# FFN phases: double-buffered XN, per-hidden-block SG and H buffers, the x low-part work split between Pool and DVE, and the XT evacuation moved to ScalarE; the attention phase adapted to two XN buffers

A Trainium2 kernel in raw Bass, reviewed for correctness before it was run.

## The reference

~~~python
import numpy as np
import jax
import jax.numpy as jnp
def _softmax(x, axis=-1):
    return jax.nn.softmax(x, axis=axis)
def _gelu(x):
    return jax.nn.gelu(x, approximate=True)
def _silu(x):
    return jax.nn.silu(x)
def _sigmoid(x):
    return jax.nn.sigmoid(x)
def _layernorm(x, axis=-1, eps=1e-05):
    m = jnp.mean(x, axis=axis, keepdims=True)
    v = jnp.var(x, axis=axis, keepdims=True)
    return (x - m) / jnp.sqrt(v + eps)
def _scatter_add(tgt, idx, src, axis=0):
    return tgt.at[idx].add(src)
def _segment_sum(src, seg, n):
    return jax.ops.segment_sum(src, seg, n)
kernel_name = 'mk_macaron_d1_jaxref_r8_d968ab'
def setup_inputs(seed: int=0):
    np.random.seed(seed)
    _w = jnp.asarray
    def _L0_attn_setup():
        import jax, jax.numpy as jnp
        import numpy as np
        D_MODEL = 128
        N_HEADS = 4
        N_KV_HEADS = 2
        HEAD_DIM = D_MODEL // N_HEADS
        N_REP = N_HEADS // N_KV_HEADS
        EPS_RMS = 1e-06
        EPS_NORM = 1e-12
        def _rmsnorm(x, w):
            var = jnp.mean(jnp.square(x), axis=-1, keepdims=True)
            return x * jax.lax.rsqrt(var + EPS_RMS) * w
        def _l2norm(x):
            n = jnp.sqrt(jnp.sum(jnp.square(x), axis=-1, keepdims=True))
            return x / jnp.maximum(n, EPS_NORM)
        key = jax.random.key(seed)
        ks = jax.random.split(key, 8)
        B, L = (2, 512)
        s = 0.02
        return {'x': jax.random.normal(ks[0], (B, L, D_MODEL), dtype=jnp.float32), 'norm_w': jnp.ones((D_MODEL,), dtype=jnp.float32), 'Wq': jax.random.normal(ks[1], (D_MODEL, N_HEADS * HEAD_DIM), dtype=jnp.float32) * s, 'Wk': jax.random.normal(ks[2], (D_MODEL, N_KV_HEADS * HEAD_DIM), dtype=jnp.float32) * s, 'Wv': jax.random.normal(ks[3], (D_MODEL, N_KV_HEADS * HEAD_DIM), dtype=jnp.float32) * s, 'Wo': jax.random.normal(ks[4], (N_HEADS * HEAD_DIM, D_MODEL), dtype=jnp.float32) * s, 'gate': jnp.asarray(0.1, dtype=jnp.float32), 'log_temperature': jnp.asarray(np.log(10.0), dtype=jnp.float32)}
    _L0_attn_in = _L0_attn_setup()
    def _L0_ffn_setup():
        import jax, jax.numpy as jnp
        import numpy as np
        DIM = 128
        HIDDEN = 384
        SCALE = 1.0 / 127.0
        def _dequant(w_int, dtype):
            return w_int.astype(dtype) * jnp.asarray(SCALE, dtype)
        key = jax.random.key(seed)
        k_x, k_g, k_u, k_d = jax.random.split(key, 4)
        x = jax.random.normal(k_x, (4, 256, DIM), dtype=jnp.float32)
        w_gate = jax.random.randint(k_g, (HIDDEN, DIM), -127, 128, dtype=jnp.int32)
        w_up = jax.random.randint(k_u, (HIDDEN, DIM), -127, 128, dtype=jnp.int32)
        w_down = jax.random.randint(k_d, (DIM, HIDDEN), -127, 128, dtype=jnp.int32)
        return {'x': x, 'w_gate': w_gate, 'w_up': w_up, 'w_down': w_down}
    _L0_ffn_in = _L0_ffn_setup()
    _d = {'L0_attn_x': _L0_attn_in['x'], 'L0_attn_norm_w': _L0_attn_in['norm_w'], 'L0_attn_Wq': _L0_attn_in['Wq'], 'L0_attn_Wk': _L0_attn_in['Wk'], 'L0_attn_Wv': _L0_attn_in['Wv'], 'L0_attn_Wo': _L0_attn_in['Wo'], 'L0_attn_gate': _L0_attn_in['gate'], 'L0_attn_log_temperature': _L0_attn_in['log_temperature'], 'L0_ffn_w_gate': _L0_ffn_in['w_gate'], 'L0_ffn_w_up': _L0_ffn_in['w_up'], 'L0_ffn_w_down': _L0_ffn_in['w_down']}
    _x0 = _d['L0_attn_x']
    _d['L0_attn_x'] = jax.random.normal(jax.random.fold_in(jax.random.key(seed), 1), (8, 1024, 128), dtype=_x0.dtype)
    del _x0
    return _d
def reference(L0_attn_x, L0_attn_norm_w, L0_attn_Wq, L0_attn_Wk, L0_attn_Wv, L0_attn_Wo, L0_attn_gate, L0_attn_log_temperature, L0_ffn_w_gate, L0_ffn_w_up, L0_ffn_w_down):
    def _L0_attn_ref(x, norm_w, Wq, Wk, Wv, Wo, gate, log_temperature):
        import jax, jax.numpy as jnp
        import numpy as np
        D_MODEL = 128
        N_HEADS = 4
        N_KV_HEADS = 2
        HEAD_DIM = D_MODEL // N_HEADS
        N_REP = N_HEADS // N_KV_HEADS
        EPS_RMS = 1e-06
        EPS_NORM = 1e-12
        def _rmsnorm(x, w):
            var = jnp.mean(jnp.square(x), axis=-1, keepdims=True)
            return x * jax.lax.rsqrt(var + EPS_RMS) * w
        def _l2norm(x):
            n = jnp.sqrt(jnp.sum(jnp.square(x), axis=-1, keepdims=True))
            return x / jnp.maximum(n, EPS_NORM)
        B, L, D = x.shape
        h = _rmsnorm(x, norm_w)
        q = (h @ Wq).reshape(B, L, N_HEADS, HEAD_DIM).transpose(0, 2, 1, 3)
        k = (h @ Wk).reshape(B, L, N_KV_HEADS, HEAD_DIM).transpose(0, 2, 1, 3)
        v = (h @ Wv).reshape(B, L, N_KV_HEADS, HEAD_DIM).transpose(0, 2, 1, 3)
        if N_REP > 1:
            k = jnp.repeat(k, N_REP, axis=1)
            v = jnp.repeat(v, N_REP, axis=1)
        q = _l2norm(q)
        k = _l2norm(k)
        scale = jnp.exp(log_temperature)
        attn = jnp.einsum('bhqd,bhkd->bhqk', q, k) * scale
        causal = jnp.tril(jnp.ones((L, L), dtype=bool))
        attn = jnp.where(causal, attn, -jnp.inf)
        attn = jax.nn.softmax(attn, axis=-1)
        out = jnp.einsum('bhqk,bhkd->bhqd', attn, v).transpose(0, 2, 1, 3).reshape(B, L, D)
        out = out @ Wo
        return x + gate * out
    def _L0_ffn_ref(x, w_gate, w_up, w_down):
        import jax, jax.numpy as jnp
        import numpy as np
        DIM = 128
        HIDDEN = 384
        SCALE = 1.0 / 127.0
        def _dequant(w_int, dtype):
            return w_int.astype(dtype) * jnp.asarray(SCALE, dtype)
        wg = _dequant(w_gate, x.dtype)
        wu = _dequant(w_up, x.dtype)
        wd = _dequant(w_down, x.dtype)
        gate = jnp.einsum('bsd,hd->bsh', x, wg)
        up = jnp.einsum('bsd,hd->bsh', x, wu)
        h = jax.nn.silu(gate) * up
        return jnp.einsum('bsh,dh->bsd', h, wd)
    x = L0_attn_x
    x = x + 0.5 * _L0_ffn_ref(_layernorm(x, axis=-1), L0_ffn_w_gate, L0_ffn_w_up, L0_ffn_w_down)
    x = x + _L0_attn_ref(_layernorm(x, axis=-1), L0_attn_norm_w, L0_attn_Wq, L0_attn_Wk, L0_attn_Wv, L0_attn_Wo, L0_attn_gate, L0_attn_log_temperature)
    x = x + 0.5 * _L0_ffn_ref(_layernorm(x, axis=-1), L0_ffn_w_gate, L0_ffn_w_up, L0_ffn_w_down)
    return x
_drawn_inputs = setup_inputs
def setup_inputs(seed=0):
    import zlib
    import numpy as np
    out = dict(_drawn_inputs(seed))
    spreads = {'L0_attn_norm_w': (1.0, 0.6)}
    factors = {'L0_attn_Wq': 64.0, 'L0_attn_Wk': 64.0, 'L0_attn_Wv': 64.0, 'L0_attn_Wo': 64.0}
    for name, (base, spread) in spreads.items():
        noise = np.random.default_rng([zlib.crc32(name.encode()), seed]).standard_normal(out[name].shape)
        drawn = base * np.exp(spread * noise) if base else spread * noise
        out[name] = jnp.asarray(drawn.astype(out[name].dtype))
    for name, factor in factors.items():
        out[name] = (out[name] * factor).astype(out[name].dtype)
    return out
~~~

## The kernel before

This version passed the check below.

Parts that the change does not touch are left out, as marked.

~~~python
import concourse.bass as bass
from concourse import mybir
from contextlib import ExitStack
dt = mybir.dt
ALU = mybir.AluOpType
ACT = mybir.ActivationFunctionType
AXX = mybir.AxisListType.X
def macaron_kernel(nc, x, norm_w, wq, wk, wv, wo, gate, log_temp, w_gate, w_up, w_down, out):
    f32, f16, bf16, i32 = dt.float32, dt.float16, dt.bfloat16, dt.int32
    P = 128
    B, L, D = x.shape
    HID = w_gate.shape[0]
    NJ = HID // P
    DQ, DK = wq.shape[1], wk.shape[1]
    HD = 32
    NH, NKV = DQ // HD, DK // HD
    NQK = NH + NKV
    TPC = 4
    CH = TPC * P
    NT = B * L // P
    NC = NT // TPC
    TPB = L // P
    QCS = L // CH
    LN_EPS, RMS_EPS, L2_MIN = 1e-5, 1e-6, 1e-12
    QSCALE = 64.0
    MASKED = -3e38
    xt = x.rearrange("b l d -> (b l) d").rearrange("(t p) d -> p t d", p=P)
    ot = out.rearrange("b l d -> (b l) d").rearrange("(t p) d -> p t d", p=P)
    ctx = ExitStack()
    with ctx:
        def sb(name, shape, d=f32):
            return ctx.enter_context(nc.sbuf_tensor(name, shape, d))
        def sem(name):
            return ctx.enter_context(nc.semaphore(name))
        X = sb("X", [P, NT, D])
# ... lines 36 to 45 left out
        w_nat = sb("w_nat", [P, 2, 3 * NJ, P], f16)
        WT = sb("WT", [P, 2, 3 * NJ, P], f16)
        qkvo = sb("qkvo", [P, DQ + 2 * DK + D])
        QKVO = sb("QKVO", [P, 2, DQ + 2 * DK + D], f16)
        NQKV = DQ + 2 * DK
        normw = sb("normw", [P, 1])
        colmax = sb("colmax", [P, 4])
        m4 = sb("m4", [4, 4])
        pw = sb("pw", [P, 4])
        ipw = sb("ipw", [P, 4])
        lomax = sb("lomax", [P, 1])
        lo1 = sb("lo1", [1, 1])
        loflag = sb("loflag", [1, 1], i32)
        k_silu = sb("k_silu", [P, 1])
        k_isilu = sb("k_isilu", [P, 1])
        k_ffn = sb("k_ffn", [P, 1])
        k_lim = sb("k_lim", [P, 1])
        k_exp = sb("k_exp", [P, 1])
        k_wo = sb("k_wo", [P, 1])
        gate_t = sb("gate_t", [P, 1])
        lt_t = sb("lt_t", [P, 1])
        bns = sb("bns", [P, TPC, 6])
        MV = [sb(f"MV{i}", [P, TPC, 2]) for i in range(2)]
        RS = [sb(f"RS{i}", [P, TPC]) for i in range(2)]
        XN = sb("XN", [P, TPC, P])
        XS = [sb(f"XS{i}", [P, 2, TPC, P], f16) for i in range(2)]
        XT = [sb(f"XT{i}", [P, 2, CH], f16) for i in range(2)]
        SG = [sb(f"SG{i}", [P, CH]) for i in range(2)]
        H = [sb(f"H{i}", [P, CH]) for i in range(2)]
        HH = [sb(f"HH{i}", [P, NJ, CH], f16) for i in range(2)]
        HL = [sb(f"HL{i}", [P, NJ, CH], f16) for i in range(2)]
        rv = sb("rv", [P, TPC])
        RMS = sb("RMS", [P, TPC])
        A1 = sb("A1", [P, TPC])
        B1 = sb("B1", [P, TPC])
        SQ = sb("SQ", [P, TPC, NQK * HD])
        SS = [sb(f"SS{i}", [P, TPC, NQK]) for i in range(2)]
        R = [sb(f"R{i}", [P, TPC, NQK]) for i in range(2)]
        QN = sb("QN", [P, TPC, NQK, HD])
        ST = sb("ST", [P, TPC, NQK, 4, HD], f16)
        QT = [sb(f"QT{i}", [P, NH, L], f16) for i in range(2)]
        KT = [sb(f"KT{i}", [P, NKV, L], f16) for i in range(2)]
        V = [sb(f"V{i}", [P, TPB, NQKV]) for i in range(2)]
        PT = [sb(f"PT{i}", [P, NH, CH]) for i in range(2)]
        PVS = sb("PVS", [P, 2, CH])
        RD = sb("RD", [P, CH])
        bridge = sb("bridge", [P, 1])
        ON = sb("ON", [P, CH])
        OH = sb("OH", [P, CH], f16)
        OL = sb("OL", [P, CH], f16)
        bank = [ctx.enter_context(nc.psum_tensor(f"bank{i}", [P, 2, CH], f32)) for i in range(4)]
        GU = bank[0:2]
        XP = bank[2][:, 0, :].bitcast(f16).rearrange("p (s n) -> p s n", s=2)
        DN = [bank[3][:, i, :].rearrange("p (t d) -> p t d", t=TPC) for i in range(2)]
        SP_ = bank[0:2]
        PVD = bank[2][:, :, :]
        MB = [bank[3][:, i, :] for i in range(2)]
        s_xin = [sem(f"s_xin{i}") for i in range(2)]
        (s_w, s_wo_in, s_one, s_wready, s_wprep, s_wt, s_wpe, s_kact, s_const) = [sem("s_" + n) for n in (
            "w", "wo_in", "one", "wready", "wprep", "wt", "wpe", "kact", "const")]
        (s_stat, s_rstd, s_xn, s_xh, s_xl, s_xp, s_xt, s_gu, s_silu, s_h, s_hh, s_hl, s_dn,
         s_res, s_out) = [sem("s_" + n) for n in (
            "stat", "rstd", "xn", "xh", "xl", "xp", "xt", "gu", "silu", "h", "hh", "hl", "dn",
            "res", "out")]
        (a_stat, a_rstd, a_coef, a_xn, a_y, a_xh, a_xl, a_sq, a_ss, a_r, a_qn, a_hi, a_h2, a_lo, a_full,
         a_free, a_cp, a_s, a_exp, a_pv, a_pvc, a_rd, a_on, a_oh, a_ol) = [sem("a_" + n) for n in (
            "stat", "rstd", "coef", "xn", "y", "xh", "xl", "sq", "ss", "r", "qn", "hi", "h2", "lo",
            "full", "free", "cp", "s", "exp", "pv", "pvc", "rd", "on", "oh", "ol")]
        block = ctx.enter_context(nc.Block())
        def drive(eng, step, n, head, tail):
            for i in range(head):
                step(i, i)
            with eng.Fori(0, (n - head - tail) // 2) as it:
                for u in range(2):
                    step(head + u, it * 2 + (head + u))
            for i in range(n - tail, n):
                step(i, i)
        def tiles(c):
            return X[:, bass.ds(c * TPC, TPC), :] if not isinstance(c, int) else \
                X[:, c * TPC:(c + 1) * TPC, :]
        def tile(c, t):
            if isinstance(c, int):
                return X[:, c * TPC + t, :]
            return X[:, bass.ds(c * TPC + t, 1), :].rearrange("p t d -> p (t d)")
        def ffn_dve(e, ph):
            def stats(k, c):
                if ph == 0:
                    e.wait_ge(s_xin[k % 2], (c - k % 2) * 8 + 16)
                g = c + NC * ph
                if k >= 1 or ph:
                    e.wait_ge(s_stat, 2 * g)
                for t in range(TPC):
                    i = e.bn_stats(bns[:, t, :], tile(c, t))
                i.then_inc(s_stat, 1)
            def aggregate(k, c):
                for t in range(TPC):
                    i = e.bn_aggr(MV[k % 2][:, t, :], bns[:, t, :])
                i.then_inc(s_stat, 1)
            def normalise(k, c):
                g = c + NC * ph
                e.wait_ge(s_rstd, 2 * g + 2)
                if k >= 1 or ph:
                    e.wait_ge(s_xh, g)
                    e.wait_ge(s_xl, g)
                for t in range(TPC):
                    i = e.tensor_scalar(XN[:, t, :], tile(c, t), MV[k % 2][:, t, 0:1],
                                        RS[k % 2][:, t:t + 1], ALU.subtract, ALU.mult)
                i.then_inc(s_xn, 1)
            def xt_out(k, c):
                e.wait_ge(s_xp, c + NC * ph + 1)
                e.tensor_copy(XT[k % 2][:, :, :], XP).then_inc(s_xt, 1)
            def hidden(k, c, j):
                n = (c + NC * ph) * NJ + j
                q = (k * NJ + j) % 2
                e.wait_ge(s_silu, n + 1)
                if (k * NJ + j) >= 2 or ph:
                    e.wait_ge(s_hh, n - 1)
                    e.wait_ge(s_hl, n - 1)
                e.scalar_tensor_tensor(H[q][:, :], SG[q][:, :], k_isilu[:, 0:1], GU[q][:, 1, :],
                                       ALU.mult, ALU.mult).then_inc(s_h, 1)
            def residual(k, c):
                e.wait_ge(s_dn, c + NC * ph + 1)
                e.scalar_tensor_tensor(tiles(c), DN[k % 2], k_ffn[:, 0:1], tiles(c),
                                       ALU.mult, ALU.add).then_inc(s_res, 1)
            def step(k, c):
                if k >= 2:
                    residual(k - 2, c - 2)
                if k + 2 < NC:
                    normalise(k + 2, c + 2)
                hidden(k, c, 0)
                hidden(k, c, 1)
                if k + 3 < NC:
                    stats(k + 3, c + 3)
                if k + 1 < NC:
                    xt_out(k + 1, c + 1)
                if k + 3 < NC:
                    e.wait_ge(s_stat, 2 * (c + 3 + NC * ph) + 1)
                hidden(k, c, 2)
                if k + 3 < NC:
                    aggregate(k + 3, c + 3)
            for c in range(3):
                stats(c, c)
                e.wait_ge(s_stat, 2 * (c + NC * ph) + 1)
                aggregate(c, c)
                if c < 2:
                    normalise(c, c)
                if c == 0:
                    xt_out(0, 0)
            drive(e, step, NC, 3, 3)
            residual(NC - 2, NC - 2)
            residual(NC - 1, NC - 1)
        def ffn_pool(e, ph):
            def rstd(k, c):
                g = c + NC * ph
                e.wait_ge(s_stat, 2 * g + 2)
                if k >= 2 or ph:
                    e.wait_ge(s_xn, g - 1)
                e.tensor_tensor(RS[k % 2][:, :], MV[k % 2][:, :, 1], eps_ln[:, :], ALU.add)\
                    .then_inc(s_rstd, 1)
                e.wait_ge(s_rstd, 2 * g + 1)
                e.tensor_tensor(RS[k % 2][:, :], RS[k % 2][:, :], nhalf[:, 0:TPC], ALU.pow)\
                    .then_inc(s_rstd, 1)
            def x_lo(k, c):
                e.wait_ge(s_xh, c + NC * ph + 1)
                e.tensor_tensor(XS[k % 2][:, 1, :, :], XN[:, :, :], XS[k % 2][:, 0, :, :],
                                ALU.subtract).then_inc(s_xl, 1)
            def h_lo(k, c, j):
                n = (c + NC * ph) * NJ + j
                e.wait_ge(s_hh, n + 1)
                e.tensor_tensor(HL[k % 2][:, j, :], H[(k * NJ + j) % 2][:, :], HH[k % 2][:, j, :],
                                ALU.subtract).then_inc(s_hl, 1)
            def step(k, c):
                if k >= 1:
                    h_lo(k - 1, c - 1, 2)
                if k + 2 < NC:
                    x_lo(k + 2, c + 2)
                h_lo(k, c, 0)
                h_lo(k, c, 1)
                if k + 3 < NC:
                    rstd(k + 3, c + 3)
            for c in range(3):
                rstd(c, c)
                if c < 2:
                    x_lo(c, c)
            drive(e, step, NC, 3, 3)
            h_lo(NC - 1, NC - 1, 2)
        def ffn_act(e, ph):
            def x_hi(k, c):
                g = c + NC * ph
                e.wait_ge(s_xn, g + 1)
                if k >= 2 or ph:
                    e.wait_ge(s_xp, g - 1)
                e.activation(XS[k % 2][:, 0, :, :], XN[:, :, :], ACT.Copy).then_inc(s_xh, 1)
            def silu(k, c, j):
                n = (c + NC * ph) * NJ + j
                q = (k * NJ + j) % 2
                e.wait_ge(s_gu, n + 1)
                if k * NJ + j >= 2 or ph:
                    e.wait_ge(s_h, n - 1)
                e.activation(SG[q][:, :], GU[q][:, 0, :], ACT.Silu, scale=k_silu[:, 0:1])\
                    .then_inc(s_silu, 1)
            def h_hi(k, c, j):
                n = (c + NC * ph) * NJ + j
                e.wait_ge(s_h, n + 1)
                if j == 0 and (k >= 2 or ph):
                    e.wait_ge(s_dn, c + NC * ph - 1)
                e.activation(HH[k % 2][:, j, :], H[(k * NJ + j) % 2][:, :], ACT.Copy)\
                    .then_inc(s_hh, 1)
            def step(k, c):
                if k >= 1:
                    h_hi(k - 1, c - 1, 2)
                silu(k, c, 0)
                if k + 2 < NC:
                    x_hi(k + 2, c + 2)
                silu(k, c, 1)
                h_hi(k, c, 0)
                silu(k, c, 2)
                h_hi(k, c, 1)
            for c in range(2):
                x_hi(c, c)
            drive(e, step, NC, 3, 3)
            h_hi(NC - 1, NC - 1, 2)
        def ffn_pe(e, ph, low):
            def x_t(k, c):
                g = c + NC * ph
                e.wait_ge(s_xl, g + 1)
                if k >= 1 or ph:
                    e.wait_ge(s_xt, g)
                for part in range(2):
                    for t in range(TPC):
                        i = e.transpose(XP[:, part, t * P:(t + 1) * P], XS[k % 2][:, part, t, :],
                                        ident16[:, :])
                i.then_inc(s_xp, 1)
            def gate_up(k, c, j):
                n = (c + NC * ph) * NJ + j
                q = (k * NJ + j) % 2
                if j == 0:
                    e.wait_ge(s_xt, c + NC * ph + 1)
                if k * NJ + j >= 2 or ph:
                    e.wait_ge(s_h, n - 1)
                for w in range(2):
                    passes = [(0, 0), (0, 1)] + [(1, 0)] * low
                    for a, (wp, xp) in enumerate(passes):
                        i = e.matmul(GU[q][:, w, :], WT[:, wp, w * NJ + j, :], XT[k % 2][:, xp, :],
                                     start=a == 0, stop=a == len(passes) - 1)
                i.then_inc(s_gu, 1)
            def down(k, c):
                g = c + NC * ph
                e.wait_ge(s_hl, (g + 1) * NJ)
                if k >= 2 or ph:
                    e.wait_ge(s_res, g - 1)
                for t in range(TPC):
                    passes = [(hp, wp, j) for hp, wp in [(0, 0), (1, 0)] + [(0, 1)] * low
                              for j in range(NJ)]
                    for a, (hp, wp, j) in enumerate(passes):
                        i = e.matmul(DN[k % 2][:, t, :],
                                     (HH, HL)[hp][k % 2][:, j, t * P:(t + 1) * P],
                                     WT[:, wp, 2 * NJ + j, :], start=a == 0,
                                     stop=a == len(passes) - 1)
                i.then_inc(s_dn, 1)
            def step(k, c):
                for j in range(NJ):
                    gate_up(k, c, j)
                    if j == 1 and k + 1 < NC:
                        x_t(k + 1, c + 1)
                if k >= 1:
# ... lines 312 to 316 left out
        NG = len(groups)
        G0 = TPC
        USES = {2: [("x", 0)], 3: [("qkv", 0, 0), ("qkv", 0, 1), ("x", 1)],
# ... lines 320 to 322 left out
        FIRST = [("x", 0), ("qkv", 0, 0), ("qkv", 0, 1), ("x", 1), ("qkv", 1, 0), ("qkv", 1, 1)] + \
                [("t", h, j) for h in range(2) for j in range(3)]
        def uses_in(k, g):
            return [u for u in USES.get(g, [])
                    if not (u[0] != "wo" and k == B - 1) and not (u == ("wo", 1) and k == 0)]
        seq = [(None, u) for u in FIRST] + [(k, u) for k in range(B) for g in range(NG)
                                            for u in uses_in(k, g)] + [(B, ("wo", 1))]
        reads = {a_cp: 0, a_free: 0}
        USE = {}
# ... lines 332 to 335 left out
        PER = {a_cp: 4, a_free: 10, a_full: 14}
        def at_batch(s, k, b, v):
            return v if k is None or isinstance(b, int) else v + (b - k) * PER[s]
        def await_full(e, k, b, u):
            n = USE[k, u][0]
# ... lines 341 to 345 left out
        def width(g):
            qc, i = groups[g]
            return CH - max(0, i - TPC * qc) * P
        def att_pe(e):
            def scores(k, b, g, hp):
                qc, i = groups[g]
                n = width(g)
                q0 = (qc + 1) * CH - n
                G = b * NG + g
                if k * NG + g >= 1:
                    e.wait_ge(a_exp, 2 * G + hp - 1)
                if hp == 0 and i == 0:
                    u = ("t", qc, 2)
                    await_read(e, *((k - 1, b - 1) if k else (None, None)), u)
# ... lines 360 to 364 left out
                if diag:
                    for h in range(2):
                        i_ = e.matmul(SP_[hp][:, h, 0:P], ident16[:, :], causal[:, :], start=False,
                                      stop=True, skip_group_check=True)
                i_.then_inc(a_s, 1)
            def weigh(k, b, g):
                qc, i = groups[g]
                n = width(g)
                G = b * NG + g
                e.wait_ge(a_exp, 2 * G + 2)
                if i == 0 and k * QCS + qc >= 1:
                    e.wait_ge(a_pvc, b * QCS + qc)
                done = i >= TPC * qc
                for h in range(NH):
                    v0 = DQ + DK + HD * (h // 2)
                    e.matmul(PVD[HD * h:HD * h + HD, 0, CH - n:CH], V[k % 2][:, i, v0:v0 + HD],
                             PT[g % 2][:, h, 0:n], start=i == 0, stop=done, skip_group_check=True)
                for h in range(NH):
                    i_ = e.matmul(PVD[HD * h:HD * h + HD, 1, CH - n:CH], ones32[:, :],
                                  PT[g % 2][:, h, 0:n], start=i == 0, stop=done,
                                  skip_group_check=True)
                i_.then_inc(a_pv, 1)
            def use(k, b, u):
# ... lines 388 to 390 left out
                if n >= 2:
                    pk, pu = seq[n - 2]
                    if k is None or isinstance(b, int):
                        await_read(e, pk, pk, pu)
                    else:
                        await_read(e, pk, b + (pk - k), pu)
                m16 = MB[q].bitcast(f16)
                if u[0] == "x":
                    half = u[1]
                    e.wait_ge(a_xl, rb * 2 + half + 1)
                    for part in range(2):
                        for t in range(TPC):
                            i_ = e.transpose(m16[:, (part * TPC + t) * P:(part * TPC + t + 1) * P],
                                             XS[half][:, part, t, :], ident16[:, :])
                elif u[0] == "qkv":
                    half = u[1]
                    await_read(e, k, b, ("x", half))
                    for t in range(2):
                        tt = 2 * u[2] + t
                        for a, (xp, wp) in enumerate([(0, 0), (1, 0), (0, 1)]):
                            i_ = e.matmul(MB[q][:, t * NQKV:(t + 1) * NQKV],
                                          XT[half][:, xp, tt * P:(tt + 1) * P],
                                          QKVO[:, wp, 0:NQKV], start=a == 0, stop=a == 2)
                elif u[0] == "t":
# ... lines 415 to 434 left out
                for g in range(NG):
                    if g + 1 < NG:
                        scores(k, b, g + 1, 0)
                        scores(k, b, g + 1, 1)
                    elif k + 1 < B:
                        scores(k + 1, b + 1, 0, 0)
                        scores(k + 1, b + 1, 0, 1)
                    weigh(k, b, g)
                    for u in uses_in(k, g):
                        use(k, b, u)
            drive(e, step, B, 1, 1)
            use(B, B, ("wo", 1))
        def att_act(e):
            def exps(k, b, g):
                n = width(g)
                G = b * NG + g
                for hp in range(2):
                    e.wait_ge(a_s, 2 * G + hp + 1)
                    if hp == 0 and k * NG + g >= 2:
                        e.wait_ge(a_pv, G - 1)
                    e.activation(PT[g % 2][:, 2 * hp:2 * hp + 2, 0:n], SP_[hp][:, :, 0:n], ACT.Exp,
                                 scale=k_exp[:, 0:1]).then_inc(a_exp, 1)
            def x_hi(m, half):
                e.wait_ge(a_xn, m + 1)
                e.activation(XS[half][:, 0, :, :], XN[:, :, :], ACT.Copy).then_inc(a_xh, 1)
            def qkv_out(kk, m, k, b, half):
                for c in range(2):
                    src = await_full(e, k, b, ("qkv", half, c))
                    t0 = half * TPC + 2 * c
                    e.activation(V[kk % 2][:, t0:t0 + 2, :], src.rearrange("p (t n) -> p t n", t=2),
                                 ACT.Copy).then_inc(a_cp, 1)
                await_read(e, k, b, ("qkv", half, 1))
                t0 = half * TPC
                if not (isinstance(m, int) and m < 1):
                    e.wait_ge(a_ss, 2 * m - 1)
                e.activation(SQ[:, :, :], V[kk % 2][:, t0:t0 + TPC, 0:DQ + DK], ACT.Square)\
                    .then_inc(a_sq, 1)
            def stack_hi(m):
                e.wait_ge(a_qn, m + 1)
                e.activation(ST[:, :, :, 0, :], QN[:, :, :, :], ACT.Copy).then_inc(a_hi, 1)
            def o_hi(m):
                e.wait_ge(a_on, m + 1)
                e.activation(OH[:, :], ON[:, :], ACT.Copy).then_inc(a_oh, 1)
            def pv_out(m, G, first=False):
                e.wait_ge(a_pv, G)
                if not first:
                    e.wait_ge(a_on, m)
                e.activation(PVS[:, :, :], PVD, ACT.Copy).then_inc(a_pvc, 1)
            for half in range(2):
                x_hi(half, half)
# ... lines 485 to 489 left out
            def step(k, b):
                m0 = 2 * (b + 1)
                for g in range(NG):
                    if g == 0 and k >= 1:
                        pv_out(b * 2 - 1, b * NG)
                    if g == G0:
# ... lines 496 to 498 left out
                    elif k + 1 < B:
                        exps(k + 1, b + 1, 0)
                    if g == 4 and k >= 1:
                        o_hi(b * 2 - 1)
                    if g == 7:
                        o_hi(b * 2)
                    if k + 1 < B:
                        if g in (1, 2):
                            x_hi(m0 + g - 1, g - 1)
                        if g in (3, 5):
                            qkv_out(k + 1, m0 + (g == 5), k, b, int(g == 5))
                        if g in (6, 8):
                            stack_hi(m0 + (g == 8))
            drive(e, step, B, 1, 1)
            pv_out(B * 2 - 1, B * NG)
            o_hi(B * 2 - 1)
        def att_pool(e):
            def rstds(m, first):
                e.wait_ge(a_stat, 2 * m + 2)
                if not first:
                    e.wait_ge(a_xn, m)
                    e.wait_ge(a_y, m)
                e.tensor_tensor(rv[:, :], MV[0][:, :, 1], eps_ln[:, :], ALU.add).then_inc(a_coef, 1)
                e.wait_ge(a_coef, 5 * m + 1)
                e.tensor_tensor(RMS[:, :], rv[:, :], eps_rms[:, :], ALU.mult).then_inc(a_coef, 1)
                e.wait_ge(a_coef, 5 * m + 2)
                e.tensor_tensor(RMS[:, :], RMS[:, :], MV[0][:, :, 1], ALU.add)
                e.tensor_tensor(rv[:, :], rv[:, :], nhalf[:, 0:TPC], ALU.pow).then_inc(a_coef, 1)
                e.wait_ge(a_coef, 5 * m + 3)
                e.tensor_tensor(RMS[:, :], RMS[:, :], nhalf[:, 0:TPC], ALU.pow).then_inc(a_rstd, 1)
                e.tensor_tensor(A1[:, :], rv[:, :], one[:, :], ALU.add).then_inc(a_coef, 1)
                e.tensor_tensor(B1[:, :], rv[:, :], MV[0][:, :, 0], ALU.mult).then_inc(a_coef, 1)
            def x_lo(m, half):
                e.wait_ge(a_xh, m + 1)
                e.tensor_tensor(XS[half][:, 1, :, :], XN[:, :, :], XS[half][:, 0, :, :],
                                ALU.subtract).then_inc(a_xl, 1)
            def norms(m, half):
                e.wait_ge(a_ss, 2 * m + 2)
                if not (isinstance(m, int) and m < 2):
                    e.wait_ge(a_qn, m - 1)
                e.tensor_tensor(R[half][:, :, :], SS[half][:, :, :],
                                nhalf[:, :].rearrange("p (t h) -> p t h", t=TPC), ALU.pow)\
                    .then_inc(a_r, 1)
            def stack_lo(m):
                e.wait_ge(a_hi, m + 1)
                e.tensor_tensor(ST[:, :, 0:NH, 2, :], QN[:, :, 0:NH, :], ST[:, :, 0:NH, 0, :],
                                ALU.subtract)
                e.tensor_tensor(ST[:, :, NH:NQK, 1, :], QN[:, :, NH:NQK, :],
                                ST[:, :, NH:NQK, 0, :], ALU.subtract).then_inc(a_lo, 1)
            def o_lo(m):
                e.wait_ge(a_oh, m + 1)
                e.tensor_tensor(OL[:, :], ON[:, :], OH[:, :], ALU.subtract).then_inc(a_ol, 1)
            for half in range(2):
                rstds(half, half == 0)
                x_lo(half, half)
            norms(0, 0)
            norms(1, 1)
            stack_lo(0)
            stack_lo(1)
            def step(k, b):
                m0 = 2 * (b + 1)
                nxt = k + 1 < B
                if nxt:
                    rstds(m0, False)
                    x_lo(m0, 0)
                    rstds(m0 + 1, False)
                    x_lo(m0 + 1, 1)
                if k >= 1:
                    o_lo(b * 2 - 1)
                if nxt:
                    norms(m0, 0)
                    norms(m0 + 1, 1)
                    stack_lo(m0)
                o_lo(b * 2)
                if nxt:
                    stack_lo(m0 + 1)
            drive(e, step, B, 1, 1)
            o_lo(B * 2 - 1)
        def att_dve(e):
            def stats(m, c, first=False):
                if not first:
                    e.wait_ge(a_coef, 5 * m)
                    e.wait_ge(a_stat, 2 * m)
                for t in range(TPC):
                    i = e.bn_stats(bns[:, t, :], tile(c, t))
                i.then_inc(a_stat, 1)
                e.wait_ge(a_stat, 2 * m + 1)
                e.memset(bridge[:, :], 0.0)
                for t in range(TPC):
                    i = e.bn_aggr(MV[0][:, t, :], bns[:, t, :])
                i.then_inc(a_stat, 1)
            def normalise(m, c, first=False):
                e.wait_ge(a_rstd, m + 1)
                if not first:
                    e.wait_ge(a_xl, m)
                for t in range(TPC):
                    i = e.tensor_scalar(XN[:, t, :], tile(c, t), MV[0][:, t, 0:1],
                                        RMS[:, t:t + 1], ALU.subtract, ALU.mult)
                i.then_inc(a_xn, 1)
            def add_norm(m, c):
                e.wait_ge(a_coef, 5 * m + 5)
                e.wait_ge(a_xn, m + 1)
                for t in range(TPC):
                    i = e.tensor_scalar(tile(c, t), tile(c, t), A1[:, t:t + 1], B1[:, t:t + 1],
                                        ALU.mult, ALU.subtract)
                i.then_inc(a_y, 1)
            def xt_out(k, b, half):
                src = await_full(e, k, b, ("x", half))
                e.tensor_copy(XT[half][:, :, :], src.bitcast(f16).rearrange("p (s n) -> p s n", s=2))\
                    .then_inc(a_free, 1)
            def sums(m, half):
                e.wait_ge(a_sq, m + 1)
                if not (isinstance(m, int) and m < 2):
                    e.wait_ge(a_r, m - 1)
                e.tensor_reduce(SS[half][:, :, :], SQ[:, :, :].rearrange("p t (h d) -> p t h d", d=HD),
                                AXX, ALU.add).then_inc(a_ss, 1)
                e.wait_ge(a_ss, 2 * m + 1)
                e.tensor_scalar(SS[half][:, :, :], SS[half][:, :, :], 1.0 / (QSCALE * QSCALE), k_lim[:, 0:1],
                                ALU.mult, ALU.max).then_inc(a_ss, 1)
            def unit(kk, m, half):
                e.wait_ge(a_r, m + 1)
# ... lines 620 to 625 left out
                    .then_inc(a_qn, 1)
            def stack_hi2(m):
                e.wait_ge(a_hi, m + 1)
                e.tensor_copy(ST[:, :, 0:NH, 1, :], ST[:, :, 0:NH, 0, :])
                e.tensor_copy(ST[:, :, NH:NQK, 2, :], ST[:, :, NH:NQK, 0, :]).then_inc(a_h2, 1)
            def t_out(kk, k, b, half, j):
                src = await_full(e, k, b, ("t", half, j)).bitcast(f16)
                src = src.rearrange("p (h n) -> p h n", h=2)
                cols = slice(half * CH, half * CH + CH)
                dst = QT[kk % 2][:, 2 * j:2 * j + 2, cols] if j < 2 else KT[kk % 2][:, :, cols]
                e.tensor_copy(dst, src).then_inc(a_free, 1)
            def o_norm(m, first=False):
                e.wait_ge(a_pvc, m + 1)
                if not first:
                    e.wait_ge(a_ol, m)
                e.reciprocal(RD[:, :], PVS[:, 1, :]).then_inc(a_rd, 1)
                e.wait_ge(a_rd, m + 1)
                e.tensor_tensor(ON[:, :], PVS[:, 0, :], RD[:, :], ALU.mult).then_inc(a_on, 1)
            def wo_out(k, b, u, c):
                src = await_full(e, k, b, u).rearrange("p (t d) -> p t d", t=TPC)
                e.scalar_tensor_tensor(tiles(c), src, k_wo[:, 0:1], tiles(c), ALU.mult, ALU.add)\
                    .then_inc(a_free, 1)
            for half in range(2):
                stats(half, half, half == 0)
                normalise(half, half, half == 0)
                add_norm(half, half)
                xt_out(None, None, half)
            sums(0, 0)
            sums(1, 1)
            for half in range(2):
                unit(0, half, half)
                stack_hi2(half)
                for j in range(3):
                    t_out(0, None, None, half, j)
            def step(k, b):
                m0 = (b + 1) * 2
                nxt = k + 1 < B
                if nxt:
                    stats(m0, m0)
                    normalise(m0, m0)
                    add_norm(m0, m0)
                    stats(m0 + 1, m0 + 1)
                    normalise(m0 + 1, m0 + 1)
                    xt_out(k, b, 0)
                    add_norm(m0 + 1, m0 + 1)
                    xt_out(k, b, 1)
                if k >= 1:
                    o_norm(b * 2 - 1)
                if nxt:
                    sums(m0, 0)
                    sums(m0 + 1, 1)
                if k >= 1:
                    wo_out(k, b, ("wo", 1), b * 2 - 1)
                if nxt:
                    unit(k + 1, m0, 0)
                    stack_hi2(m0)
                o_norm(b * 2, k == 0)
                if nxt:
                    for j in range(3):
                        t_out(k + 1, k, b, 0, j)
                    unit(k + 1, m0 + 1, 1)
                    stack_hi2(m0 + 1)
                wo_out(k, b, ("wo", 0), b * 2)
                if nxt:
                    for j in range(3):
                        t_out(k + 1, k, b, 1, j)
            drive(e, step, B, 1, 1)
# ... lines 693 to 697 left out
        def _(e):
            e.dma_start(X[:, 0:TPC, :], xt[:, 0:TPC, :]).then_inc(s_xin[0], 16)
            e.dma_start(w_int[:, 0:NJ, :], w_gate.rearrange("(j p) d -> p j d", p=P)).then_inc(s_w, 16)
            e.dma_start(w_int[:, NJ:2 * NJ, :], w_up.rearrange("(j p) d -> p j d", p=P))\
                .then_inc(s_w, 16)
            e.dma_start(w_int[:, 2 * NJ:3 * NJ, :], w_down.rearrange("d (j p) -> d j p", p=P))\
                .then_inc(s_w, 16)
            e.dma_start(X[:, TPC:2 * TPC, :], xt[:, TPC:2 * TPC, :]).then_inc(s_xin[1], 16)
            for c in range(2, NC):
                e.wait_ge(s_xin[c % 2], (c // 2) * 16)
                e.dma_start(X[:, c * TPC:(c + 1) * TPC, :], xt[:, c * TPC:(c + 1) * TPC, :])\
                    .then_inc(s_xin[c % 2], 16)
            for c in range(NC):
# ... lines 711 to 751 left out
        def _(e):
# ... lines 753 to 782 left out
            link(e.tensor_copy(w_nat[:, 0, :, :], w_flt[:, :, :]))
            link(e.tensor_tensor(w_nat[:, 1, :, :], w_flt[:, :, :], w_nat[:, 0, :, :], ALU.subtract))
            e.tensor_reduce(lomax[:, :], w_nat[:, 1, :, :].rearrange("p a b -> p (a b)"), AXX,
                            ALU.max, apply_absolute_value=True).then_inc(s_wprep, 1)
# ... lines 787 to 797 left out
            link(e.tensor_copy(QKVO[:, 0, :], qkvo[:, :]))
            link(e.tensor_tensor(QKVO[:, 1, :], qkvo[:, :], QKVO[:, 0, :], ALU.subtract))
            link(e.tensor_scalar(k_silu[:, :], pw[:, 0:1], 1.0 / 127.0, None, ALU.mult))
            link(e.reciprocal(k_isilu[:, :], k_silu[:, :]))
            link(e.tensor_scalar(k_ffn[:, :], k_silu[:, :], k_silu[:, 0:1], 0.5 / 127.0, ALU.mult,
                                 ALU.mult))
            link(e.tensor_scalar(k_ffn[:, :], k_ffn[:, :], pw[:, 1:2], None, ALU.mult))
# ... lines 805 to 845 left out
_INS = ["L0_attn_x", "L0_attn_norm_w", "L0_attn_Wq", "L0_attn_Wk", "L0_attn_Wv", "L0_attn_Wo",
        "L0_attn_gate", "L0_attn_log_temperature", "L0_ffn_w_gate", "L0_ffn_w_up", "L0_ffn_w_down"]
def kernel(**inputs):
    import numpy as _np
    import concourse.bacc as _bacc
    from concourse.bass_utils import run_bass_kernel_spmd as _run
    nc = _bacc.Bacc("TRN2", target_bir_lowering=False, num_devices=1)
    arrays, args = {}, []
    for name in _INS:
# ... lines 855 to 858 left out
        args.append(nc.dram_tensor(f"in_{name}", a.shape, mybir.dt.from_np(a.dtype),
                                   kind="ExternalInput").ap())
    shape = arrays["in_L0_attn_x"].shape
    args.append(nc.dram_tensor("result", shape, mybir.dt.float32, kind="ExternalOutput").ap())
# ... lines 863 to 866 left out
~~~

## The change

The change loosens the FFN pipeline. `XN` gets two buffers, and `SG` and `H` get one buffer for each of the three hidden blocks, so producers wait for a use one block (for `XN`, one chunk) further back. DVE is relieved of the PSUM-to-`XT` copy, which ScalarE now does, and takes the f16 low part of odd chunks while Pool keeps the even ones. Because two engines now finish low parts, `s_xl` becomes one semaphore per parity, counted in twos so that waits can be written from the loop index without a division. The attention phase uses `XN[half]` and waits one chunk later.

~~~diff
--- before.py
+++ after.py
@@ -66,13 +66,13 @@
         lt_t = sb("lt_t", [P, 1])
         bns = sb("bns", [P, TPC, 6])
         MV = [sb(f"MV{i}", [P, TPC, 2]) for i in range(2)]
         RS = [sb(f"RS{i}", [P, TPC]) for i in range(2)]
-        XN = sb("XN", [P, TPC, P])
+        XN = [sb(f"XN{i}", [P, TPC, P]) for i in range(2)]
         XS = [sb(f"XS{i}", [P, 2, TPC, P], f16) for i in range(2)]
         XT = [sb(f"XT{i}", [P, 2, CH], f16) for i in range(2)]
-        SG = [sb(f"SG{i}", [P, CH]) for i in range(2)]
-        H = [sb(f"H{i}", [P, CH]) for i in range(2)]
+        SG = [sb(f"SG{i}", [P, CH]) for i in range(NJ)]
+        H = [sb(f"H{i}", [P, CH]) for i in range(NJ)]
         HH = [sb(f"HH{i}", [P, NJ, CH], f16) for i in range(2)]
         HL = [sb(f"HL{i}", [P, NJ, CH], f16) for i in range(2)]
         rv = sb("rv", [P, TPC])
         RMS = sb("RMS", [P, TPC])
@@ -99,14 +99,15 @@
         DN = [bank[3][:, i, :].rearrange("p (t d) -> p t d", t=TPC) for i in range(2)]
         SP_ = bank[0:2]
         PVD = bank[2][:, :, :]
         MB = [bank[3][:, i, :] for i in range(2)]
+        s_xl = [sem(f"s_xl{i}") for i in range(2)]
         s_xin = [sem(f"s_xin{i}") for i in range(2)]
         (s_w, s_wo_in, s_one, s_wready, s_wprep, s_wt, s_wpe, s_kact, s_const) = [sem("s_" + n) for n in (
             "w", "wo_in", "one", "wready", "wprep", "wt", "wpe", "kact", "const")]
-        (s_stat, s_rstd, s_xn, s_xh, s_xl, s_xp, s_xt, s_gu, s_silu, s_h, s_hh, s_hl, s_dn,
+        (s_stat, s_rstd, s_xn, s_xh, s_xp, s_xt, s_gu, s_silu, s_h, s_hh, s_hl, s_dn,
          s_res, s_out) = [sem("s_" + n) for n in (
-            "stat", "rstd", "xn", "xh", "xl", "xp", "xt", "gu", "silu", "h", "hh", "hl", "dn",
+            "stat", "rstd", "xn", "xh", "xp", "xt", "gu", "silu", "h", "hh", "hl", "dn",
             "res", "out")]
         (a_stat, a_rstd, a_coef, a_xn, a_y, a_xh, a_xl, a_sq, a_ss, a_r, a_qn, a_hi, a_h2, a_lo, a_full,
          a_free, a_cp, a_s, a_exp, a_pv, a_pvc, a_rd, a_on, a_oh, a_ol) = [sem("a_" + n) for n in (
             "stat", "rstd", "coef", "xn", "y", "xh", "xl", "sq", "ss", "r", "qn", "hi", "h2", "lo",
@@ -126,8 +127,12 @@
         def tile(c, t):
             if isinstance(c, int):
                 return X[:, c * TPC + t, :]
             return X[:, bass.ds(c * TPC + t, 1), :].rearrange("p t d -> p (t d)")
+        def ffn_x_lo(e, k, c, ph):
+            e.wait_ge(s_xh, c + NC * ph + 1)
+            e.tensor_tensor(XS[k % 2][:, 1, :, :], XN[k % 2][:, :, :], XS[k % 2][:, 0, :, :],
+                            ALU.subtract).then_inc(s_xl[k % 2], 2)
         def ffn_dve(e, ph):
             def stats(k, c):
                 if ph == 0:
                     e.wait_ge(s_xin[k % 2], (c - k % 2) * 8 + 16)
@@ -143,55 +148,50 @@
                 i.then_inc(s_stat, 1)
             def normalise(k, c):
                 g = c + NC * ph
                 e.wait_ge(s_rstd, 2 * g + 2)
-                if k >= 1 or ph:
-                    e.wait_ge(s_xh, g)
-                    e.wait_ge(s_xl, g)
+                if k >= 2 or ph:
+                    e.wait_ge(s_xl[k % 2], g - k % 2)
                 for t in range(TPC):
-                    i = e.tensor_scalar(XN[:, t, :], tile(c, t), MV[k % 2][:, t, 0:1],
+                    i = e.tensor_scalar(XN[k % 2][:, t, :], tile(c, t), MV[k % 2][:, t, 0:1],
                                         RS[k % 2][:, t:t + 1], ALU.subtract, ALU.mult)
                 i.then_inc(s_xn, 1)
-            def xt_out(k, c):
-                e.wait_ge(s_xp, c + NC * ph + 1)
-                e.tensor_copy(XT[k % 2][:, :, :], XP).then_inc(s_xt, 1)
             def hidden(k, c, j):
                 n = (c + NC * ph) * NJ + j
                 q = (k * NJ + j) % 2
                 e.wait_ge(s_silu, n + 1)
-                if (k * NJ + j) >= 2 or ph:
-                    e.wait_ge(s_hh, n - 1)
-                    e.wait_ge(s_hl, n - 1)
-                e.scalar_tensor_tensor(H[q][:, :], SG[q][:, :], k_isilu[:, 0:1], GU[q][:, 1, :],
+                if k >= 1 or ph:
+                    e.wait_ge(s_hh, n - NJ + 1)
+                    e.wait_ge(s_hl, n - NJ + 1)
+                e.scalar_tensor_tensor(H[j][:, :], SG[j][:, :], k_isilu[:, 0:1], GU[q][:, 1, :],
                                        ALU.mult, ALU.mult).then_inc(s_h, 1)
             def residual(k, c):
                 e.wait_ge(s_dn, c + NC * ph + 1)
                 e.scalar_tensor_tensor(tiles(c), DN[k % 2], k_ffn[:, 0:1], tiles(c),
                                        ALU.mult, ALU.add).then_inc(s_res, 1)
             def step(k, c):
                 if k >= 2:
                     residual(k - 2, c - 2)
+                hidden(k, c, 0)
                 if k + 2 < NC:
                     normalise(k + 2, c + 2)
-                hidden(k, c, 0)
                 hidden(k, c, 1)
                 if k + 3 < NC:
                     stats(k + 3, c + 3)
-                if k + 1 < NC:
-                    xt_out(k + 1, c + 1)
-                if k + 3 < NC:
                     e.wait_ge(s_stat, 2 * (c + 3 + NC * ph) + 1)
                 hidden(k, c, 2)
                 if k + 3 < NC:
                     aggregate(k + 3, c + 3)
+                if k + 2 < NC and k % 2:
+                    ffn_x_lo(e, k + 2, c + 2, ph)
             for c in range(3):
                 stats(c, c)
                 e.wait_ge(s_stat, 2 * (c + NC * ph) + 1)
                 aggregate(c, c)
                 if c < 2:
                     normalise(c, c)
-                if c == 0:
-                    xt_out(0, 0)
+                if c == 1:
+                    ffn_x_lo(e, c, c, ph)
             drive(e, step, NC, 3, 3)
             residual(NC - 2, NC - 2)
             residual(NC - 1, NC - 1)
         def ffn_pool(e, ph):
@@ -204,72 +204,74 @@
                     .then_inc(s_rstd, 1)
                 e.wait_ge(s_rstd, 2 * g + 1)
                 e.tensor_tensor(RS[k % 2][:, :], RS[k % 2][:, :], nhalf[:, 0:TPC], ALU.pow)\
                     .then_inc(s_rstd, 1)
-            def x_lo(k, c):
-                e.wait_ge(s_xh, c + NC * ph + 1)
-                e.tensor_tensor(XS[k % 2][:, 1, :, :], XN[:, :, :], XS[k % 2][:, 0, :, :],
-                                ALU.subtract).then_inc(s_xl, 1)
             def h_lo(k, c, j):
                 n = (c + NC * ph) * NJ + j
                 e.wait_ge(s_hh, n + 1)
-                e.tensor_tensor(HL[k % 2][:, j, :], H[(k * NJ + j) % 2][:, :], HH[k % 2][:, j, :],
+                e.tensor_tensor(HL[k % 2][:, j, :], H[j][:, :], HH[k % 2][:, j, :],
                                 ALU.subtract).then_inc(s_hl, 1)
             def step(k, c):
                 if k >= 1:
                     h_lo(k - 1, c - 1, 2)
-                if k + 2 < NC:
-                    x_lo(k + 2, c + 2)
                 h_lo(k, c, 0)
+                if k + 2 < NC and not k % 2:
+                    ffn_x_lo(e, k + 2, c + 2, ph)
                 h_lo(k, c, 1)
                 if k + 3 < NC:
                     rstd(k + 3, c + 3)
             for c in range(3):
                 rstd(c, c)
-                if c < 2:
-                    x_lo(c, c)
+                if c == 0:
+                    ffn_x_lo(e, c, c, ph)
             drive(e, step, NC, 3, 3)
             h_lo(NC - 1, NC - 1, 2)
         def ffn_act(e, ph):
             def x_hi(k, c):
                 g = c + NC * ph
                 e.wait_ge(s_xn, g + 1)
                 if k >= 2 or ph:
                     e.wait_ge(s_xp, g - 1)
-                e.activation(XS[k % 2][:, 0, :, :], XN[:, :, :], ACT.Copy).then_inc(s_xh, 1)
+                e.activation(XS[k % 2][:, 0, :, :], XN[k % 2][:, :, :], ACT.Copy).then_inc(s_xh, 1)
+            def xt_out(k, c):
+                e.wait_ge(s_xp, c + NC * ph + 1)
+                e.activation(XT[k % 2][:, :, :], XP, ACT.Copy).then_inc(s_xt, 1)
             def silu(k, c, j):
                 n = (c + NC * ph) * NJ + j
                 q = (k * NJ + j) % 2
                 e.wait_ge(s_gu, n + 1)
-                if k * NJ + j >= 2 or ph:
-                    e.wait_ge(s_h, n - 1)
-                e.activation(SG[q][:, :], GU[q][:, 0, :], ACT.Silu, scale=k_silu[:, 0:1])\
+                if k >= 1 or ph:
+                    e.wait_ge(s_h, n - NJ + 1)
+                e.activation(SG[j][:, :], GU[q][:, 0, :], ACT.Silu, scale=k_silu[:, 0:1])\
                     .then_inc(s_silu, 1)
             def h_hi(k, c, j):
                 n = (c + NC * ph) * NJ + j
                 e.wait_ge(s_h, n + 1)
                 if j == 0 and (k >= 2 or ph):
                     e.wait_ge(s_dn, c + NC * ph - 1)
-                e.activation(HH[k % 2][:, j, :], H[(k * NJ + j) % 2][:, :], ACT.Copy)\
+                e.activation(HH[k % 2][:, j, :], H[j][:, :], ACT.Copy)\
                     .then_inc(s_hh, 1)
             def step(k, c):
                 if k >= 1:
                     h_hi(k - 1, c - 1, 2)
                 silu(k, c, 0)
+                silu(k, c, 1)
                 if k + 2 < NC:
                     x_hi(k + 2, c + 2)
-                silu(k, c, 1)
+                if k + 1 < NC:
+                    xt_out(k + 1, c + 1)
+                silu(k, c, 2)
                 h_hi(k, c, 0)
-                silu(k, c, 2)
                 h_hi(k, c, 1)
             for c in range(2):
                 x_hi(c, c)
+            xt_out(0, 0)
             drive(e, step, NC, 3, 3)
             h_hi(NC - 1, NC - 1, 2)
         def ffn_pe(e, ph, low):
             def x_t(k, c):
                 g = c + NC * ph
-                e.wait_ge(s_xl, g + 1)
+                e.wait_ge(s_xl[k % 2], g - k % 2 + 2)
                 if k >= 1 or ph:
                     e.wait_ge(s_xt, g)
                 for part in range(2):
                     for t in range(TPC):
@@ -455,9 +457,9 @@
                     e.activation(PT[g % 2][:, 2 * hp:2 * hp + 2, 0:n], SP_[hp][:, :, 0:n], ACT.Exp,
                                  scale=k_exp[:, 0:1]).then_inc(a_exp, 1)
             def x_hi(m, half):
                 e.wait_ge(a_xn, m + 1)
-                e.activation(XS[half][:, 0, :, :], XN[:, :, :], ACT.Copy).then_inc(a_xh, 1)
+                e.activation(XS[half][:, 0, :, :], XN[half][:, :, :], ACT.Copy).then_inc(a_xh, 1)
             def qkv_out(kk, m, k, b, half):
                 for c in range(2):
                     src = await_full(e, k, b, ("qkv", half, c))
                     t0 = half * TPC + 2 * c
@@ -529,9 +531,9 @@
                 e.tensor_tensor(A1[:, :], rv[:, :], one[:, :], ALU.add).then_inc(a_coef, 1)
                 e.tensor_tensor(B1[:, :], rv[:, :], MV[0][:, :, 0], ALU.mult).then_inc(a_coef, 1)
             def x_lo(m, half):
                 e.wait_ge(a_xh, m + 1)
-                e.tensor_tensor(XS[half][:, 1, :, :], XN[:, :, :], XS[half][:, 0, :, :],
+                e.tensor_tensor(XS[half][:, 1, :, :], XN[half][:, :, :], XS[half][:, 0, :, :],
                                 ALU.subtract).then_inc(a_xl, 1)
             def norms(m, half):
                 e.wait_ge(a_ss, 2 * m + 2)
                 if not (isinstance(m, int) and m < 2):
@@ -586,14 +588,14 @@
                 e.memset(bridge[:, :], 0.0)
                 for t in range(TPC):
                     i = e.bn_aggr(MV[0][:, t, :], bns[:, t, :])
                 i.then_inc(a_stat, 1)
-            def normalise(m, c, first=False):
+            def normalise(m, c, half):
                 e.wait_ge(a_rstd, m + 1)
-                if not first:
-                    e.wait_ge(a_xl, m)
+                if not (isinstance(m, int) and m < 2):
+                    e.wait_ge(a_xl, m - 1)
                 for t in range(TPC):
-                    i = e.tensor_scalar(XN[:, t, :], tile(c, t), MV[0][:, t, 0:1],
+                    i = e.tensor_scalar(XN[half][:, t, :], tile(c, t), MV[0][:, t, 0:1],
                                         RMS[:, t:t + 1], ALU.subtract, ALU.mult)
                 i.then_inc(a_xn, 1)
             def add_norm(m, c):
                 e.wait_ge(a_coef, 5 * m + 5)
@@ -646,9 +648,9 @@
                 e.scalar_tensor_tensor(tiles(c), src, k_wo[:, 0:1], tiles(c), ALU.mult, ALU.add)\
                     .then_inc(a_free, 1)
             for half in range(2):
                 stats(half, half, half == 0)
-                normalise(half, half, half == 0)
+                normalise(half, half, half)
                 add_norm(half, half)
                 xt_out(None, None, half)
             sums(0, 0)
             sums(1, 1)
@@ -661,12 +663,12 @@
                 m0 = (b + 1) * 2
                 nxt = k + 1 < B
                 if nxt:
                     stats(m0, m0)
-                    normalise(m0, m0)
+                    normalise(m0, m0, 0)
                     add_norm(m0, m0)
                     stats(m0 + 1, m0 + 1)
-                    normalise(m0 + 1, m0 + 1)
+                    normalise(m0 + 1, m0 + 1, 1)
                     xt_out(k, b, 0)
                     add_norm(m0 + 1, m0 + 1)
                     xt_out(k, b, 1)
                 if k >= 1:
~~~

## The check

The check is the build for the chip, then a run in the instruction-level simulator with its race detector on. The run must end, and the outputs must be finite and agree with the reference within bounds. The ways it can end:

A. it passes
B. a data race: two accesses to the same memory (SBUF, PSUM or DRAM) that nothing orders, a PSUM bank conflict among them
C. a semaphore race: a wait that different increments can meet, or an increment or clear that is not ordered with a wait and can change what the wait sees
D. deadlock or hang: instructions wait on each other for ever, whether the build finds the cycle, the simulator stops, or the run times out
E. NaN or inf turns up in an output or on the way
F. wrong values: finite, but they differ from the reference by more than the check allows
G. a read of memory that was never written or still holds another tile's data, or an access out of bounds
H. the build refuses the kernel: no space, an operand or instruction that the hardware rules do not allow, or a check of the builder such as low-precision accumulation
I. the chip stops the program with an error

## The review, before the run

Constants: NC = 16 and NJ = 3. `drive` runs k = 0..2, then five trips with k = 3, 4, then k = 13..15. The parity of k always equals the parity of c.

**s_xl counts.** Pool does chunk 0 and, through `not k % 2`, chunks 2..14. DVE does chunk 1 and, through `k % 2`, chunks 3..15. Each semaphore therefore has one incrementing engine and reaches 16 per phase.
- `normalise` waits `g - k % 2`, which means every earlier chunk of that parity. Chunk 5 waits for 4, that is chunks 1 and 3.
- `x_t` waits `g - k % 2 + 2`. At the start of phase 1, g = 16 waits for 18 and g = 17 waits for 18, each meaning one new increment.

**XN.** `normalise` on chunk g overwrites the buffer of g-2. `ffn_x_lo` of g-2 waited on `s_xh`, so `x_hi` has also finished. DVE's own normalise-to-x_lo read-after-write is ordered through `s_xn`, ACT and `s_xh`. In attention, `a_xl >= m - 1` covers chunk m-2. At entry to attention and to phase 1, DVE has already waited on PE work (`s_dn`, or `await_full` for the x transposes) that follows the last XN readers.

**XS.** `x_hi` waits `s_xp >= g - 1`, so both halves of chunk g-2 have been transposed. In attention, `x_hi` of m is ordered after the transposes of m-2, because DVE's `xt_out` comes earlier in its stream than the next batch's `normalise`.

**XP and XT.** PE rewrites XP after `s_xt >= g`, which only ACT increments now. `xt_out(k+1)` waits for `x_t(k+1)`, which PE issues after `gate_up(k, 1)`. All reads of XT by chunk k-1 are therefore over. The last XP read is known to PE through `gate_up(15, 0)` before bank 2 becomes PVD.

**SG, H, GU.**
- `silu` n waits `s_h >= n - 2`, so hidden n-3 has read `SG[j]`.
- `hidden` n waits for `s_hh` and `s_hl` at n - 2, so `H[j]` is free.
- GU still alternates by `q`, and `gate_up` keeps `s_h >= n - 1`. Hidden n-2 implies silu n-2, so both of its banks are free.
- `s_hh` and `s_hl` still advance in the order of n.

**Deadlock.**
- Prologue: normalise 0, x_hi 0, x_lo 0 (Pool), x_t 0. Pool's rstd 1 then releases normalise 1, x_hi 1, and x_lo 1 on DVE. ACT's `xt_out(0, 0)` needs only x_t 0.
- Step k: ACT's `x_hi(k+2)` needs DVE's normalise, which follows hidden (k,0), and silu (k,0) is already issued for that.
- `xt_out(k+1)` needs x_t(k+1), hence x_lo(k+1), which was issued in step k-1 on either engine.
- silu (k,2) needs hidden (k,0). `residual(k-2)` needs down(k-2) at the end of PE step k-1. No cycle appears.
- The tail guards `k + 2 < NC` and `k + 1 < NC` match across engines; the last low part is chunk 15, at k = 13.

**MV, RS, bns.** Aggregate k+3 follows normalise k+1, which had waited on the `rstd` that reads MV. Moving the `s_stat` wait before `hidden(k, c, 2)` is harmless.

**Space.** The change adds 6 KiB per partition to roughly 165 KiB, which fits. One more semaphore is needed.

**Numerics.** The XT copy is f16 to f16 through fp32. DVE's subtract has the same operands as Pool's. XP is a legal ACT source in PSUM.

**Stale names.** Every visible use of `XN` is indexed, and no call to the removed `x_lo` or DVE `xt_out` is left in the FFN code. Uses in omitted lines cannot be seen.

**Least trusted place.** `then_inc(s_xl[k % 2], 2)` is the weakest point. The Trainium skill's main page says compute semaphores increment by 1, and no other visible compute instruction adds anything else. A builder that insisted on 1 would refuse it. Since `then_inc` takes a count, an increment of 2 is probably accepted.

Chances: A 82%, B 4%, C 2%, D 3%, E 1%, F 2%, G 1%, H 4%, I 1%.

Forecast: A.

## The result

The version passed the check.

## Why

The run ended with values within bounds and no race, hang or build refusal. The reasons below come from counting the printed code. The slips are not run.

**Two engines finishing the low parts.** `s_xl` is one semaphore per parity, and each is fed by one engine per phase. Pool does chunks 0, 2, ..., 14, and DVE does 1, 3, ..., 15. Each finish adds 2.
- `x_t` waits `g - k % 2 + 2`. This is 2 for g = 0 and 1, 4 for g = 2 and 3, and 18 for g = 16 and 17.
- One phase leaves 8 × 2 = 16 on each semaphore, so 18 in phase 1 means exactly one new low part.
- Had the increment stayed 1 with these waits, `x_t` of chunk 0 would wait for 2 on `s_xl[0]`. The next even increment belongs to chunk 2, whose `normalise` also waits for 2, so the pipeline would stop.

**`XN[k % 2]`.** `normalise` of chunk g waits `g - k % 2`, so the low part of g-2 is done. That low part waited on `s_xh`, so `x_hi` of g-2 is done as well. One wait therefore covers both readers, and dropping the old direct `s_xh` wait is safe.

**`H[j]` and `SG[j]`.** With three buffers the last user is n-3. `hidden` waits `s_hh` and `s_hl` at `n - NJ + 1` = n-2, and `silu` waits `s_h` at n-2. Both counts mean that n-3 has been read. If `H` had stayed on `q` under the looser count, `hidden` n could overwrite the tile of n-2 while Pool or ACT still read it.

**`GU[q]`.** It was not widened, and its wait was not loosened. `gate_up` keeps `s_h >= n - 1`. Hidden n-2 has then read the up half, and it had waited for silu n-2, which read the gate half.

**`XT` on ScalarE.** `xt_out(k + 1)` waits for `x_t(k + 1)`, which PE issues after `gate_up(k, c, 1)`. The readers of `XT` from chunk k-1 are earlier in PE order. PE writes `XP` again only after `s_xt >= g`.

**Order within a step.** This is the tightest part.
- ACT runs silu 0, silu 1, `x_hi(k+2)`, `xt_out(k+1)`, silu 2. DVE runs hidden 0, `normalise(k+2)`, hidden 1, stats, hidden 2, and, when k is odd, its low part last.
- Hidden 2 needs silu 2. Silu 2 sits behind `xt_out(k+1)`, which needs the low part of chunk k+1. That low part was issued in step k-1 (in the prologue when k is 0), on Pool or DVE.
- If DVE issued the low part of k+1 after hidden 2 of step k, hidden 2 would hold the low part that it indirectly waits for.
- If ACT put `x_hi(k+2)` before silu 0, `normalise` would sit behind hidden 0, and hidden 0 would wait for that silu.

**Attention.** `a_xl >= m - 1` covers chunk m-2, the last user of `XN[half]`. `rstds(m0 + 1)` also follows `x_lo(m0)` in Pool's code, and `normalise` waits for it.

**Increment of 2.** The build and the simulator accepted `then_inc(s_xl[k % 2], 2)` on compute instructions.

Not settled: what the left-out lines contain, among them the end of the PE step, and whether the change saves time. No timing is shown.

## On a chip

The simulator's pass does not show that a compute instruction's increment of 2 behaves the same on silicon: the Trainium skill's main page states an increment of 1 for compute semaphores. The new low-part subtract on VectorE reads two SBUF tensors, so by the SBUF page it can block or be blocked by Pool instructions that read SBUF; that affects time, and no run shown measures it.

## The review in hindsight

The forecast was right. Two steps decided it. The first was the parity count of `s_xl`, including "At the start of phase 1, g = 16 waits for 18 and g = 17 waits for 18, each meaning one new increment." The second was the walk through a step, which found that the low part for `xt_out(k+1)` is "issued in step k-1 on either engine".

The place named as least trusted, the increment of 2, was accepted by the build and the simulator. The review weighed it fairly, since no other visible compute instruction adds more than 1.

One sentence is inaccurate: "Moving the `s_stat` wait before `hidden(k, c, 2)` is harmless." That wait already stood before `hidden(k, c, 2)`. The change only removed `xt_out` from between the stats and the wait. The conclusion is unaffected, because DVE there waits for its own earlier instruction.

## What to carry to other kernels

When a producer's work is split between two engines, give each engine's share its own semaphore, and recount every wait at the first chunk, at the steady state and at the start of a second phase. When a buffer goes from two copies to N, change the index in every reader and writer together with the wait distance of the writer that reuses the buffer, and check that a buffer left at two copies keeps its old distance. When an operation moves to another engine, list both engines' order within one step and confirm that what it waits for was issued in an earlier step or stands ahead of anything that depends on it.
